# A change to a kernel

A Trainium2 kernel in raw Bass. Each change is traced through the code before it is run; then its result is given, and at the end why.

## The inputs

From the reference program:

~~~python
kernel_name = 'mk_xattn_ffn_d1_seqx_r8_71bc03'
~~~

The reference program's inputs, by name, type and shape:

~~~text
x: float32 [16, 128, 128]
ctx_1024: float32 [16, 128, 128]
L0_xattn_Wq: float32 [8, 64]
L0_xattn_bq: float32 [64]
L0_xattn_Wk: float32 [8, 64]
L0_xattn_bk: float32 [64]
L0_xattn_Wv: float32 [8, 64]
L0_xattn_bv: float32 [64]
L0_xattn_Wo: float32 [1024, 128]
L0_xattn_bo: float32 [128]
L0_ffn_router_w: float32 [128, 8]
L0_ffn_wv: float32 [8, 128, 512]
L0_ffn_sv: float32 [8, 1, 512]
L0_ffn_w: float32 [8, 128, 512]
L0_ffn_s: float32 [8, 1, 512]
L0_ffn_w1: float32 [8, 512, 128]
L0_ffn_s1: float32 [8, 1, 128]
~~~

## The kernel

This version passes the check below. Parts that the changes do not touch are left out, as marked.

~~~python
import math
from contextlib import ExitStack
import concourse.bass as bass
from concourse import mybir
ALU = mybir.AluOpType
ACT = mybir.ActivationFunctionType
AX_X = mybir.AxisListType.X
F32 = mybir.dt.float32
I32 = mybir.dt.int32
U32 = mybir.dt.uint32
P = 128
NT = 16
G = 4
NG = NT // G
H = 16
HD = 8
# ... lines 17 to 47 left out
def xattn_moe_kernel(nc, x, ctx, Wq, bq, Wk, bk, Wv, bv, Wo, bo, router_w, wv, sv, w, s, w1, s1, out):
    stack = ExitStack()
    with stack:
        def sb(name, shape, dt=F32):
            return stack.enter_context(nc.sbuf_tensor(name, shape, dt))
        def sem(name):
            return stack.enter_context(nc.semaphore(name))
        bank = [stack.enter_context(nc.psum_tensor(f"bank{i}", [P, 512], F32)) for i in range(8)]
# ... lines 56 to 70 left out
        ident = sb("ident", [P, P])
        ones = sb("ones", [P, P])
        before = sb("before", [P, P])
        head_mask = sb("head_mask", [P, H])
# ... lines 75 to 88 left out
        qT_rep = sb("qT_rep", [DK, H, HD])
# ... lines 90 to 93 left out
        bias_col = sb("bias_col", [P, 1])
        o_projT = sb("o_projT", [P, P])
        out_biasT = sb("out_biasT", [P, HD])
        q_proj = sb("q_proj", [P, HD + 1, H])
# ... lines 98 to 102 left out
        ctx_ig = sb("ctx_ig", [P, NT, HD, H])
# ... lines 104 to 110 left out
        qk = sb("qk", [P, 2, HD, H * H])
        neg_max = sb("neg_max", [P, 2, H])
        scoresT = sb("scoresT", [P, 2, P])
# ... lines 114 to 122 stand in the diff
        root_p = sb("root_p", [P, G])
        sum2 = sb("sum2", [P, NT])
# ... lines 125 to 196 left out
        ld_small, ld_wo, ld_bo, ld_router, ld_sv = (sem(n) for n in (
            "ld_small", "ld_wo", "ld_bo", "ld_router", "ld_sv"))
        ld_x = [sem(f"ld_x{g}") for g in range(NG)]
        ld_ctx = [sem(f"ld_ctx{g}") for g in range(NG)]
        ld_wv, ld_wg, ld_gs, ld_w1, ld_s1 = (sem(n) for n in ("ld_wv", "ld_wg", "ld_gs", "ld_w1", "ld_s1"))
        pool_set = sem("pool_set")
        setup_pe, setup_dve, setup_step = sem("setup_pe"), sem("setup_dve"), sem("setup_step")
        ln1_mv, ln1_rstd, ln1_shift = sem("ln1_mv"), sem("ln1_rstd"), sem("ln1_shift")
        ln1_eps, ln1_centre = sem("ln1_eps"), sem("ln1_centre")
        ln1_stats = sem("ln1_stats")
        ctx_turned = sem("ctx_turned")
        xn_ready, xnT_psum, xnT_ready = sem("xn_ready"), sem("xnT_psum"), sem("xnT_ready")
# ... lines 209 to 218 stand in the diff
            sem(n) for n in ("mv2_ready", "eps2_ready", "rstd2_ready", "centre2_ready", "shift2_ready"))
        xn2_ready, carry_ready, meta_ready = sem("xn2_ready"), sem("carry_ready"), sem("meta_ready")
        rows_ready, xn2T_psum, xn2T_ready, logits_psum = (
            sem(n) for n in ("rows_ready", "xn2T_psum", "xn2T_ready", "logits_psum"))
        logits_shifted, logits_exp, picked_ready, gates_ready, rank_psum, pos_ready = (
            sem(n) for n in ("logits_shifted", "logits_exp", "picked_ready", "gates_ready", "rank_psum", "pos_ready"))
        route_step = sem("route_step")
        scattered = [[sem(f"scattered{g}_{b}") for b in range(2)] for g in range(NG)]
        counts_psum, counts_read, table_step, early_ready, mid_ready, table_ready, spared = (
            sem(n) for n in ("counts_psum", "counts_read", "table_step", "early_ready", "mid_ready", "table_ready", "spared"))
        pool_table, left_ready = sem("pool_table"), sem("left_ready")
        prefilled = [sem(f"prefilled{g}") for g in range(NG)]
        xs_loaded = [sem(f"xs_loaded{b}") for b in range(XB)]
        y_sent = [sem(f"y_sent{b}") for b in range(XB)]
        xsT_psum, xsT_ready, gate_psum, val_psum = (
            sem(n) for n in ("xsT_psum", "xsT_ready", "gate_psum", "val_psum"))
        g_tile_ready, v_tile_ready = sem("g_tile_ready"), sem("v_tile_ready")
        act_ready, hid_ready, y_psum, yo_ready = (sem(n) for n in ("act_ready", "hid_ready", "y_psum", "yo_ready"))
# ... lines 237 to 239 left out
        got_rows = [sem(f"got_rows{n}") for n in range(len(CHUNKS))]
        pair_sum, fin_ready, stored = sem("pair_sum"), sem("fin_ready"), sem("stored")
# ... lines 242 to 254 stand in the diff
            t = g * G + (AHEAD + j - lag)
            if isinstance(t, int) and not 0 <= t < NT:
                return None
            return t, (AHEAD + j - lag) % 2
# ... lines 259 to 262 left out
        def group_at(g, j, lag):
            if (AHEAD + j - lag) % G:
                return None
            n = g + (AHEAD + j - lag) // G
            return None if isinstance(n, int) and not 0 <= n < NG else (n,)
# ... lines 268 to 273 left out
        def second_on(t):
            return not isinstance(t, int) or t >= 2
        def first_on(t):
            return not isinstance(t, int) or t >= 1
# ... lines 278 to 280 left out
        def values(eng, t, b, g0, g1):
            many = g1 - g0
            keys = ctx_sb[:, t, :].rearrange("p (g i) -> p g i", g=H)
            return eng.tensor_tensor(pv[:, b, g0:g1, :, :],
                                     probs[:, b, :, g0:g1].rearrange("p h g -> p g h").unsqueeze(3).to_broadcast([P, many, H, HD]),
                                     keys[:, g0:g1, :].unsqueeze(2).to_broadcast([P, many, H, HD]), ALU.mult)
# ... lines 287 to 291 left out
        def ffn_steps(eng, ffn, first, between=None, late=None):
            for k in range(first, XB):
# ... lines 294 to 315 left out
        def experts_of(eng, table, at, many):
            table(eng.tensor_tensor_scan(tile_end[:, :], ones[:, 0:E], n_tiles[:, :], 0.0, ALU.mult, ALU.add))
            table(eng.tensor_tensor(passed[:, 0:many, :], tile_no[:, 0:many, :],
                                    tile_end[:, :].unsqueeze(1).to_broadcast([P, many, E]), ALU.is_ge))
            table(eng.tensor_reduce(tile_e[:, at], passed[:, 0:many, :], AX_X, ALU.add))
            table(eng.tensor_scalar(w_off[:, at], tile_e[:, at], float(E - 1), float(F), ALU.min, ALU.mult))
            table(eng.tensor_scalar(s_off[:, at], tile_e[:, at], float(E - 1), float(P), ALU.min, ALU.mult))
        def jumps_of(eng, table, at, many):
            table(eng.tensor_tensor(jumps[:, 0:many, :], passed[:, 0:many, :],
                                    jump[:, :].unsqueeze(1).to_broadcast([P, many, E]), ALU.mult))
            table(eng.tensor_reduce(tile_row[:, at], jumps[:, 0:many, :], AX_X, ALU.add))
        def pair_of(n):
            t0, many = CHUNKS[n]
            first = t0 % G * P
            part = fin[:, t0 // G, first:first + many * P].rearrange("p (t d) -> p t d", t=many)
            return got_of(t0, many).rearrange("p t (k d) -> p t k d", k=TOP), part, x_sb[:, t0:t0 + many, :]
        twice = lambda w: w.unsqueeze(1).to_broadcast([w.shape[0], 2, DK])
        SMALL = ((q9[0:HD, :], Wq), (k9[0:HD, :], Wk), (q9[HD:HD + 1, :], bq.unsqueeze(0)),
                 (v9[0:HD, :].rearrange("p (a v) -> p a v", a=2), twice(Wv)), (k9[HD:HD + 1, :], bk.unsqueeze(0)),
                 (v9[HD:HD + 1, :].rearrange("p (a v) -> p a v", a=2), twice(bv.unsqueeze(0))))
        out_rows = out.rearrange("t p d -> p t d")
        with nc.Block() as block:
            @block.sync
            def _(sp):
# ... lines 340 to 364 left out
                for n in range(NG):
                    rows = blocks[:, n * G * P:(n + 1) * G * P, :].rearrange("e (p r) w -> p e (r w)", p=P)
                    sp.dma_start(rows, pad_rows[:, :, :].rearrange("p r w -> p (r w)").unsqueeze(1).to_broadcast([P, E, G * ROWW])).then_inc(
# ... lines 368 to 396 left out
                for level, end in enumerate((*COVER, SENT)):
                    for b in range(XB):
                        sp.wait_ge(y_sent[b], 16 * len(range(b, end, XB)))
# ... lines 400 to 407 left out
            def _(pool):
# ... lines 409 to 414 left out
                built(pool.memset(ident[:, :], 0.0))
                built(pool.affine_select(out=ident[:, :], in_=ident[:, :], compare_op=ALU.not_equal, fill=1.0,
                                         base=0, pattern=[[-1, P]], channel_multiplier=1))
                built(pool.memset(head_mask[:, :], SCALE))
                built(pool.affine_select(out=head_mask[:, :], in_=head_mask[:, :], compare_op=ALU.is_ge, fill=0.0,
                                         base=0, pattern=[[-HD, H]], channel_multiplier=1))
                built(pool.affine_select(out=head_mask[:, :], in_=head_mask[:, :], compare_op=ALU.is_ge, fill=0.0,
                                         base=HD - 1, pattern=[[HD, H]], channel_multiplier=-1))
# ... lines 423 to 444 left out
                for g in range(NG):
# ... lines 446 to 456 left out
                    pool.tensor_tensor(vtmp[:, at], mv[:, at, 0], rstd[:, at], ALU.mult).then_inc(ln1_centre, 1)
                    pool.wait_ge(ln1_centre, g + 1)
                    pool.tensor_tensor(shift[:, at], ones[:, at], vtmp[:, at], ALU.subtract).then_inc(ln1_shift, 1)
                def second_rstd(n, first=0, end=G, done=None):
                    done = n + 1 if done is None else done
                    at, of = slice(n * G + first, n * G + end), slice(first, end)
                    pool.wait_ge(mean2_ready, n * G + end)
                    pool.tensor_tensor(centre2[:, of], mv2[:, at, 0], root_p[:, of], ALU.mult).then_inc(centre2_ready, 1)
                    pool.wait_ge(mv2_ready, n * G + end)
                    pool.tensor_tensor(vtmp2[:, of], mv2[:, at, 1], eps[:, of], ALU.add).then_inc(eps2_ready, 1)
                    pool.wait_ge(eps2_ready, done)
                    pool.tensor_tensor(rstd2[:, of], vtmp2[:, of], minus_half[:, of], ALU.pow).then_inc(rstd2_ready, 1)
                    pool.wait_ge(rstd2_ready, done)
# ... lines 470 to 486 stand in the diff
                            if lag in to_send:
                                scatters(a[0], max([0] + [to_send[m] for m in to_send if m < lag]), to_send[lag])
                def scatters(n, first, end):
                    if first == 0:
# ... lines 491 to 495 left out
                    for m in range(first, end):
# ... lines 497 to 511 left out
                def left_table(after_mid):
# ... lines 513 to 518 left out
                    else:
                        table(pool.tensor_tensor(early[:, 0:E], early_end[:, 1:], early_end[:, 0:E], ALU.subtract))
                        table(pool.tensor_scalar(jump_left[:, :], early[:, 1:E + 1], float(P), float(REGION), ALU.mult, ALU.add))
# ... lines 522 to 527 left out
                second_rstd(NG - 1, 0, G - 1, NG)
                scatters(NG - 2, 2, 4)
                second_rstd(NG - 1, G - 1, G, NG + 1)
# ... lines 531 to 560 left out
            def _(act):
# ... lines 562 to 568 left out
                act.dma_start(out_bias[HD:HD + 1, :], bo.unsqueeze(0)).then_inc(ld_bo, 16)
                act.dma_start(sv_rows[:, :], sv.rearrange("e a (c p) -> (e a c) p", p=P)).then_inc(ld_sv, 16)
                act.dma_start(router[:, :], router_w).then_inc(ld_router, 16)
                def turn(g):
                    at = slice(g * G, g * G + G)
                    act.wait_ge(ld_ctx[g], 16)
                    nc.scalar.copy(ctx_ig[:, at, :, :],
                                   ctx_sb[:, at, :].rearrange("p t (h i) -> p t i h", h=H)).then_inc(ctx_turned, 1)
                def load_gelu():
                    nc.scalar.activation(pause_act[:, :], eps[:, 0:1], ACT.Gelu_apprx_tanh)
# ... lines 579 to 590 stand in the diff
                        if first_on(t):
                            act.wait_ge(s_psum, t)
                        nc.scalar.copy(scoresT[:, :, :].rearrange("p c t -> p (c t)"),
                                       bank[2][:, 0:2 * P]).then_inc(sT_ready, 1)
                    for n, turns in enumerate(((-1, 0), (-1, 3), (0, 0), (0, 1))):
# ... lines 596 to 602 stand in the diff
                    if a := tile_at(g, j, -2):
                        t, b = a
                        act.wait_ge(xnT_psum, t + 1)
                        if t >= G:
                            act.wait_ge(s_psum, t - (G - 1))
# ... lines 608 to 620 stand in the diff
                        act.wait_ge(ld_w1, 16)
                        act.wait_ge(sv_ready, 1)
                    first = sum(SHARES[n] for n in SHARES if n < now)
                    for c in range(first, first + SHARES[now]):
                        chunk = w1_sb[:, c * P:c * P + P]
                        nc.scalar.activation(chunk, chunk, ACT.Copy, scale=sv_col[:, c:c + 1]).then_inc(w1_scaled, 1)
                def first_normed(t):
                    if t % G == 0:
                        act.wait_ge(ln1_shift, t // G + 1)
                    if second_on(t):
# ... lines 631 to 644 stand in the diff
                                         accum_out=sum2[:, t:t + 1]).then_inc(x2_ready, 1)
                def second_mean(t):
                    act.wait_ge(x2_ready, t + 1)
                    nc.scalar.activation(mv2[:, t, 0:1], sum2[:, t:t + 1], ACT.Copy,
                                         scale=-float(P) ** -1.5).then_inc(mean2_ready, 1)
                def second_squares(t):
                    act.wait_ge(mean2_ready, t + 1)
                    nc.scalar.activation(squares[:, t % 2, :], x_sb[:, t, :], ACT.Square, scale=float(P) ** -0.5,
                                         bias=mv2[:, t, 0:1], accum_out=mv2[:, t, 1:2]).then_inc(mv2_ready, 1)
                def gates_in(n):
                    rows, gates = rows_of[set_of(n)], gates_of[set_of(n)]
                    act.wait_ge(gates_ready, n + 1)
                    nc.scalar.copy(rows[:, :, :, P + 1], gates[:, :, :]).then_inc(meta_ready, 1)
                def exponentials(t):
                    act.wait_ge(s_shifted, t + 1)
                    if second_on(t):
                        act.wait_ge(pv_pool, t - 1)
                        act.wait_ge(pv_dve, t - 1)
                    nc.scalar.activation(probs[:, t % 2, :, :], shifted[:, t % 2, :, :], ACT.Exp).then_inc(p_ready, 1)
                def normed(n, first=0, end=G, done=None):
                    act.wait_ge(shift2_ready, n + 1 if done is None else done)
                    act.wait_ge(rows_ready, (n + 1) * TOP)
                    act.wait_ge(xn2T_psum, n + 1)
                    for m in range(first, end):
                        t = n * G + m
                        nc.scalar.activation(xn2[:, m, :], x_sb[:, t, :], ACT.Identity, scale=rstd2[:, m:m + 1],
                                             bias=shift2[:, m:m + 1]).then_inc(xn2_ready, 1)
                def turned(n):
                    act.wait_ge(xn2T_psum, n + 2)
                    act.wait_ge(logits_psum, n + 1)
                    nc.scalar.copy(xn2T[:, :, :].rearrange("p t n -> p (t n)"), bank[6][:, :]).then_inc(xn2T_ready, 1)
                def rows_but_gates(n):
                    act.wait_ge(xn2_ready, n * G + G)
                    rows = rows_of[set_of(n)]
                    rows_i = rows[:, :, :, :].bitcast(I32)
                    if n == 2:
                        landed(act, 0)
                    for k in range(TOP):
                        nc.scalar.copy(rows[:, :, k, 0:P], xn2[:, :, :]).then_inc(rows_ready, 1)
                    nc.scalar.copy(rows_i[:, :, :, P], dest[:, bass.ds(n * G, G), :]).then_inc(meta_ready, 1)
# ... lines 685 to 687 left out
                def value_weights(t, c):
# ... lines 689 to 696 left out
                    if second_on(t):
                        act.wait_ge(val_psum, t - 1)
                    nc.scalar.copy(v_tile[:, c % 2, :], v_sb[:, bass.ds(at, F)]).then_inc(v_tile_ready, 1)
                def rows_turned(t, c):
                    act.wait_ge(xsT_psum, t + 1)
                    nc.scalar.copy(xsT[:, c % 2, :], bank[0][:, 0:P]).then_inc(xsT_ready, 1)
                def gelu(t, c):
                    act.wait_ge(gate_psum, t + 1)
                    if second_on(t):
# ... lines 706 to 712 left out
                    if a := ffn_tile(i, k, 1, (1,)):
                        gelu(*a[:2])
# ... lines 715 to 734 stand in the diff
                value_weights(1, 1)
                gelu(0, 0)
                second_mean(NT - 1)
                second_squares(NT - 1)
# ... lines 739 to 741 left out
                normed(NG - 1, 0, G - 1, NG)
# ... lines 743 to 745 left out
                normed(NG - 1, G - 1, G, NG + 1)
                rows_turned(4, 4)
                turned(NG - 1)
# ... lines 749 to 755 left out
                rows_but_gates(NG - 1)
# ... lines 757 to 759 left out
                gates_in(NG - 1)
# ... lines 761 to 765 left out
            def _(pe):
                pe.sem_inc(logits_psum, 1)
                pe.sem_inc(xn2T_psum, 1)
                def keep_warm(many, at=bank[7]):
                    for _ in range(many):
                        nc.tensor.matmul(at[:, 0:P], ident[:, :], ident[:, :], start=True, stop=True)
# ... lines 772 to 774 left out
                nc.tensor.transpose(bank[0][0:DK, 0:HD + 1], q9[:, :], ident[0:HD + 1, 0:HD + 1])
                nc.tensor.transpose(bank[0][0:DK, 16:17 + HD], k9[:, :], ident[0:HD + 1, 0:HD + 1])
                nc.tensor.transpose(bank[0][:, 32:33 + HD], v9[:, :], ident[0:HD + 1, 0:HD + 1]).then_inc(setup_pe, 1)
# ... lines 778 to 784 left out
                def value_product():
                    pe.wait_ge(ld_sv, 16)
                    nc.tensor.transpose(bank[6][:, 0:E * FC], sv_rows[:, :], ident[0:E * FC, 0:E * FC])
# ... lines 788 to 793 left out
                def value_turned():
                    pe.wait_ge(setup_dve, 4)
                    nc.tensor.transpose(bank[7][:, 0:P], o_projT[:, :], ident[:, :])
                    nc.tensor.transpose(bank[7][0:HD, P:2 * P], out_biasT[:, :], ident[:, :]).then_inc(setup_pe, 1)
                def step(g, j):
                    t_now = g * G + j
                    if a := tile_at(g, j, -1):
                        t, b = a
                        pe.wait_ge(xnT_ready, t + 1)
                        if second_on(t):
# ... lines 804 to 811 left out
                    if a := tile_at(g, j, -2):
                        t, b = a
                        pe.wait_ge(xn_ready, t + 1)
                        if first_on(t):
                            pe.wait_ge(xnT_ready, t)
                        nc.tensor.transpose(bank[0][:, 0:P], xn[:, b, :], ident[:, :]).then_inc(xnT_psum, 1)
                        if isinstance(t, int) and t < 2:
                            keep_warm(2)
                    if a := tile_at(g, j, 0):
                        t, b = a
                        if first_on(t):
                            pe.wait_ge(sT_ready, t)
                        pe.wait_ge(qk_ready, t + 1)
                        for c in range(2):
                            part = bank[2][:, c * P:(c + 1) * P]
                            for i in range(HD):
# ... lines 828 to 845 stand in the diff
                        for c in range(2):
# ... lines 847 to 856 stand in the diff
                        value_turned()
                    if isinstance(g, int) and (g, j) == (0, G - 1):
                        pe.wait_ge(ld_router, 16)
                def value_sum(t):
                    if not first_on(t):
                        pe.wait_ge(sv_ready, 1)
# ... lines 863 to 868 stand in the diff
                    if first_on(t):
                        pe.wait_ge(x2_ready, t)
                    for key in range(H):
                        if t == NT - 1 and key == H // 2:
                            pe.wait_ge(pv_dve, NT + 1)
                        mm = nc.tensor.matmul(bank[4][:, 0:P], pv[:, t % 2, key, :, :].rearrange("p h i -> p (h i)"), ident[:, :],
                                              start=(key == 0), stop=(key == H - 1), is_transpose=True)
                    mm.then_inc(zT_psum, 1)
                def output_sum(t):
                    pe.wait_ge(zT_ready, t + 1)
                    o = bank[4][:, P:2 * P]
                    nc.tensor.matmul(o, zT[:, t % 2, :], o_proj[:, :], start=True, stop=False)
                    nc.tensor.matmul(o, bias_col[:, :].to_broadcast([P, P]), ident[:, :], start=False, stop=False,
                                     is_transpose=True)
                    nc.tensor.matmul(o, ident[:, :], x_sb[:, t, :], start=False, stop=True).then_inc(o_psum, 1)
                def second_turn(n):
                    pe.wait_ge(xn2T_ready, n + 1)
                    for m in range(G):
                        pe.wait_ge(xn2_ready, n * G + (m + 1))
                        mm = nc.tensor.transpose(bank[6][:, m * P:m * P + P], xn2[:, m, :], ident[:, :])
                    mm.then_inc(xn2T_psum, 1)
                def router_product(n):
                    pe.wait_ge(xn2T_ready, n + 2)
                    pe.wait_ge(pos_ready, n + 1)
                    if n >= EARLY_G:
                        pe.wait_ge(counts_read, n - EARLY_G + 1)
                    for m in range(G):
                        mm = nc.tensor.matmul(bank[7][:, m * E:m * E + E], xn2T[:, m, :], router[:, :],
                                              start=True, stop=True)
                    mm.then_inc(logits_psum, 1)
                def places(n):
                    pe.wait_ge(picked_ready, n + 1)
                    rank = bank[7][:, 64:64 + G * E]
                    nc.tensor.matmul(rank, before[:, :], picked_at(n), start=True, stop=False)
                    nc.tensor.matmul(rank, ones[:, :], runs[:, :, 0:G].rearrange("p e t -> p t e"),
                                     start=False, stop=True).then_inc(rank_psum, 1)
# ... lines 905 to 917 left out
                    return pe.value_load(w_off[0:1, bass.ds(t, 1)], min_val=0, max_val=(E - 1) * F)
                def turn_rows(t, c, r):
# ... lines 920 to 925 stand in the diff
                    pe.wait_ge(v_tile_ready, t + 1)
                    pe.wait_ge(xsT_ready, t + 1)
                    if second_on(t):
# ... lines 929 to 941 left out
                def down(t, c):
# ... lines 943 to 948 left out
                    elif second_on(t):
# ... lines 950 to 956 left out
                def ffn(i, k):
# ... lines 958 to 960 left out
                        products(*a[:2], ahead=k + 1 < XB)
                    if a := ffn_tile(i, k, 0, (0,)):
# ... lines 963 to 974 stand in the diff
                products(0, 0)
                turn_rows(2, 2, 0)
# ... lines 977 to 982 left out
                second_turn(NG - 1)
                products(3, 3)
                router_product(NG - 1)
# ... lines 986 to 991 left out
                places(NG - 1)
                down(4, 4)
                ffn_steps(pe, ffn, 4, {5: lambda: counts(NG)})
                nc.tensor.matmul(bank[7][:, 0:LAST * P], ident[:, :], x_sb[:, DONE[-2]:, :].rearrange("p t d -> p (t d)"),
# ... lines 996 to 1004 left out
            def _(dve):
# ... lines 1006 to 1028 left out
                small(v.tensor_copy(qT_rep[:, :, :], bank[0][0:DK, 0:HD].unsqueeze(1).to_broadcast([DK, H, HD])))
                small(v.tensor_reduce(wq_sum[:, :], bank[0][0:DK, 0:HD], AX_X, ALU.add))
                small(v.tensor_scalar(bq_rep[:, :], bank[0][0:DK, HD:HD + 1].to_broadcast([DK, P]), wq_sum[:, 0:1], None,
# ... lines 1032 to 1042 left out
                small(v.tensor_tensor(q_proj[:, :, :], bank[1][:, 0:HD + 1].unsqueeze(2).to_broadcast([P, HD + 1, H]),
                                      head_mask[:, :].unsqueeze(1).to_broadcast([P, HD + 1, H]), ALU.mult))
                v.scalar_tensor_tensor(q_proj[:, :, :], bank[1][:, 16:17 + HD].unsqueeze(2).to_broadcast([P, HD + 1, H]),
                                       SCALE / P, q_proj[:, :, :], ALU.mult, ALU.add).then_inc(setup_dve, 1)
# ... lines 1047 to 1060 left out
                def step(g, j):
                    if a := tile_at(g, j, 0):
# ... lines 1063 to 1066 left out
                        if second_on(t):
                            dve.wait_ge(sT_psum, t - 1)
                        v.tensor_tensor(qk[:, b, :, :].rearrange("p i (h g) -> p i h g", h=H),
# ... lines 1070 to 1075 stand in the diff
                            for n in range(2, NG):
                                statistics(n)
# ... lines 1078 to 1091 stand in the diff
                    b = t % 2
                    dve.wait_ge(s_psum, t + 1)
                    scores = bank[3][:, 0:H * H].rearrange("p (h g) -> p h g", h=H)
                    v.tensor_reduce(neg_max[:, b, :], scores, AX_X, ALU.max, negate=True).then_inc(max_ready, 1)
                    dve.wait_ge(max_ready, t + 1)
                    if second_on(t):
# ... lines 1098 to 1117 stand in the diff
                    maxima(n)
                    ranked(n)
# ... lines 1120 to 1131 left out
                def ranked(n):
# ... lines 1133 to 1136 left out
                    v.tensor_tensor(pick[:, :, :, :], expert_col.unsqueeze(1).to_broadcast([P, TOP, G, E]),
                                    order[:, :, 0:TOP].rearrange("p t k -> p k t").unsqueeze(3).to_broadcast([P, TOP, G, E]),
# ... lines 1139 to 1143 left out
                    v.tensor_tensor_scan(runs[:, :, :].rearrange("p e t -> p (e t)"),
                                         keep[:, :, :].rearrange("p e t -> p (e t)"),
                                         picked_of[n % 2][:, :, :].rearrange("p e t -> p (e t)"),
                                         0.0, ALU.mult, ALU.add).then_inc(picked_ready, 1)
                    v.tensor_reduce(carry_at(n + 1), picked_of[n % 2][:, :, :], AX_X, ALU.add).then_inc(carry_ready, 1)
                def positions(n):
                    gates, pos = gates_of[set_of(n)], pos_of[set_of(n)]
                    if n == 2:
                        landed(dve, 0)
                    dve.wait_ge(rank_psum, n + 1)
                    dve.wait_ge(logits_exp, n + 1)
                    v.tensor_reduce(r_sum, r3[:, :, 0:E], AX_X, ALU.add).then_inc(route_step, 1)
                    rank = bank[7][:, 64:64 + G * E].rearrange("p (t e) -> p t e", t=G)
                    v.tensor_tensor(slot_of[:, :, :, :], pick[:, :, :, :],
                                    rank.unsqueeze(1).to_broadcast([P, TOP, G, E]), ALU.mult).then_inc(route_step, 1)
                    dve.wait_ge(route_step, n * CHAIN + 12)
                    v.reciprocal(r_inv, r_sum).then_inc(route_step, 1)
                    dve.wait_ge(route_step, n * CHAIN + 14)
                    v.tensor_reduce(place, slot_of[:, :, :, :], AX_X, ALU.add).then_inc(route_step, 1)
                    v.tensor_tensor(gates[:, :, :], r3[:, :, E:], wide(r_inv)([P, G, TOP]), ALU.mult).then_inc(gates_ready, 1)
                    dve.wait_ge(route_step, n * CHAIN + 15)
                    v.tensor_copy(pos[:, :, :], place).then_inc(pos_ready, 1)
                    dve.wait_ge(carry_ready, n + 1)
# ... lines 1167 to 1173 left out
                def early_counts():
                    dve.wait_ge(counts_psum, 1)
                    v.tensor_tensor(over[:, :, 0:most], in_bank.unsqueeze(2).to_broadcast([P, E, most]),
                                    tile_edges[:, :, 1:most + 1], ALU.is_ge).then_inc(counts_read, 1)
                def early_table():
                    at = slice(0, EARLY)
                    dve.wait_ge(counts_read, 1)
                    table(v.tensor_reduce(n_tiles[:, :], over[:, :, 0:most], AX_X, ALU.add))
                    table(v.tensor_scalar(jump[:, :], n_tiles[:, :], -float(P), float(REGION), ALU.mult, ALU.add))
                    experts_of(v, table, at, EARLY)
                    jumps_of(v, table, at, EARLY)
                    v.scalar_tensor_tensor(row_off[:, at], tile_no[:, at, 0], float(P), tile_row[:, at],
                                           ALU.mult, ALU.add).then_inc(early_ready, 1)
                middle, late = slice(EARLY, MID), slice(MID, TILES)
                def mid_table():
                    dve.wait_ge(counts_psum, 2)
                    dve.wait_ge(left_ready, 1)
                    v.tensor_tensor(over[:, :, 0:MID_G * G], in_bank.unsqueeze(2).to_broadcast([P, E, MID_G * G]),
# ... lines 1192 to 1194 left out
                    table(v.scalar_tensor_tensor(jump[:, :], n_tiles[:, :], -float(P), jump_left[:, :], ALU.mult, ALU.add))
# ... lines 1196 to 1198 left out
                    v.scalar_tensor_tensor(row_off[:, middle], left_no[:, 0:MIDDLE], float(P), tile_row[:, middle],
                                           ALU.mult, ALU.add).then_inc(mid_ready, 1)
# ... lines 1201 to 1203 left out
                def late_ends():
                    dve.wait_ge(counts_psum, 3)
                    dve.wait_ge(left_ready, 2)
                    table(v.tensor_tensor(over2[:, :, :, :].rearrange("p a e t -> p (a e) t"),
                                          bank[7][:, 128:128 + LEVELS * E].unsqueeze(2).to_broadcast([P, LEVELS * E, NT]),
                                          tile_edges[:, :, :].unsqueeze(1).to_broadcast([P, LEVELS, E, NT]), ALU.is_gt))
                    table(v.tensor_reduce(ends[:, :, :], over2[:, :, :, :], AX_X, ALU.add))
                    table(v.tensor_copy(early[:, E:LEVELS * E], flat(ends[:, 0:LEVELS - 1, :])))
                def late_tiles():
                    table(v.tensor_tensor(jump2[:, :, :], levels(early[:, 1:LEVELS * E + 1]), ends[:, :, :], ALU.subtract))
                    table(v.scalar_tensor_tensor(jump2[:, :, :], jump2[:, :, :], float(P), next_region[:, :, :], ALU.mult, ALU.add))
                    table(v.tensor_tensor(n_tiles2[:, :, :], ends[:, :, :], levels(early[:, 0:LEVELS * E]), ALU.subtract))
                    table(v.tensor_tensor_scan(tile_end2[:, :], ones[:, 0:LEVELS * E], flat(n_tiles2[:, :, :]), 0.0, ALU.mult, ALU.add))
                def late_passed():
                    table(v.tensor_tensor(passed2[:, :, :], tile_no[:, 0:LEFT, 0].unsqueeze(2).to_broadcast([P, LEFT, LEVELS * E]),
                                          tile_end2[:, :].unsqueeze(1).to_broadcast([P, LEFT, LEVELS * E]), ALU.is_ge))
                def late_experts():
                    table(v.tensor_reduce(laps[:, :], passed2[:, :, :], AX_X, ALU.add))
                    for a in range(1, LEVELS):
                        table(v.scalar_tensor_tensor(tile_e[:, late], passed2[:, :, a * E - 1], -float(E),
                                                     laps[:, :] if a == 1 else tile_e[:, late], ALU.mult, ALU.add))
                def late_offsets():
                    table(v.tensor_tensor(jumps2[:, :, :], passed2[:, :, :],
                                          flat(jump2[:, :, :]).unsqueeze(1).to_broadcast([P, LEFT, LEVELS * E]), ALU.mult))
                    table(v.tensor_scalar(w_off[:, late], tile_e[:, late], float(E - 1), float(F), ALU.min, ALU.mult))
                    table(v.tensor_scalar(s_off[:, late], tile_e[:, late], float(E - 1), float(P), ALU.min, ALU.mult))
                def late_rows():
                    table(v.tensor_reduce(tile_row[:, late], jumps2[:, :, :], AX_X, ALU.add))
                    v.scalar_tensor_tensor(row_off[:, late], left_no[:, :], float(P), tile_row[:, late],
                                           ALU.mult, ALU.add).then_inc(table_ready, 1)
                def gate_weights(t, c):
# ... lines 1235 to 1239 left out
                    if second_on(t):
                        dve.wait_ge(gate_psum, t - 1)
                    v.tensor_tensor(g_tile[:, c % 2, :], g_sb[:, bass.ds(at, F)], g_scale[:, bass.ds(at, F)],
                                    ALU.mult).then_inc(g_tile_ready, 1)
                def hidden(t, c):
                    dve.wait_ge(val_psum, t + 1)
                    dve.wait_ge(act_ready, t + 1)
                    if second_on(t):
                        dve.wait_ge(y_psum, t - 1)
                    v.tensor_tensor(hid[:, c % 2, :], bank[3 + c % 2][:, :], act_sb[:, c % 2, :],
                                    ALU.mult).then_inc(hid_ready, 1)
                def gated(t, c):
# ... lines 1252 to 1255 left out
                    v.scalar_tensor_tensor(yo[:, c % XB, :], y_bank(t, c)[:, 0:P], xs[:, c % XB, P + 1:P + 2],
                                           s1_sb[:, bass.ds(off, P)], ALU.mult, ALU.mult).then_inc(yo_ready, 1)
                def ffn(i, k):
# ... lines 1259 to 1261 left out
                        hidden(*a[:2])
                    if a := ffn_tile(i, k, 0, (0,)):
# ... lines 1264 to 1278 stand in the diff
                gate_weights(2, 2)
                hidden(1, 1)
# ... lines 1281 to 1293 left out
                positions(NG - 1)
# ... lines 1295 to 1336 left out
~~~

## The check

Each version is built for the chip and then run in the instruction-level simulator with its race detector on. The run must end, and the outputs must be finite and agree with the reference within bounds. A version can fail by a data race, a semaphore race, a deadlock, NaN or inf, wrong values, a read of memory that it has not written, or a refusal by the build. The simulator fills memory that was never written with NaN and refuses most reads of bytes that still belong to an earlier tile. The race detector takes semaphore waits and drains, with what follows from them, as order. Queue order serves between TensorE's matmuls and transposes, except in the row-tile case below; on another engine it does not order a compute instruction's write after an earlier compute instruction's read, whatever the distance. It also counts as data races, when nothing orders them, two engines on one PSUM bank and 32-partition quadrant, reads included; two matmuls from different row tiles of one tiling mode into one bank and quadrant; and two Pool instructions in which different Q7 cores both read or both write the same 16 partitions, the cores being counted from each operand's start partition. A wait on an engine's compute instruction covers its earlier compute instructions. Most reads of SBUF or PSUM bytes last written under another tensor's name are refused, padding included.

## Change 1, to the kernel above

~~~diff
--- before.py
+++ after.py
@@ -114,9 +114,10 @@
         shifted = sb("shifted", [P, 2, H, H])
         probs = sb("probs", [P, 2, H, H])
         rowsum = sb("rowsum", [P, 2, H])
-        rowinv = sb("rowinv", [P, 2, H])
+        rowinv = sb("rowinv", [P, 2, H, HD])
         pv = sb("pv", [P, 2, H, H, HD])
         zT = sb("zT", [P, 2, P])
+        invT = sb("invT", [P, 2, P])
         mv2 = sb("mv2", [P, NT, 2])
         vtmp2 = sb("vtmp2", [P, G])
         centre2 = sb("centre2", [P, G])
@@ -209,10 +210,11 @@
         q_psum, qk_ready = sem("q_psum"), sem("qk_ready")
         sT_psum, sT_ready = sem("sT_psum"), sem("sT_ready")
         s_psum, max_ready, s_shifted = sem("s_psum"), sem("max_ready"), sem("s_shifted")
-        p_ready, sum_ready, inv_ready, p_normed = (sem(n) for n in ("p_ready", "sum_ready", "inv_ready", "p_normed"))
+        p_ready, sum_ready, inv_ready = (sem(n) for n in ("p_ready", "sum_ready", "inv_ready"))
         pv_pool, pv_dve = sem("pv_pool"), sem("pv_dve")
         zT_psum, zT_ready, o_psum, x2_ready = (sem(n) for n in ("zT_psum", "zT_ready", "o_psum", "x2_ready"))
         sv_ready, bias_psum = sem("sv_ready"), sem("bias_psum")
+        inv_psum, invT_ready = sem("inv_psum"), sem("invT_ready")
         w1_scaled = sem("w1_scaled")
         mean2_ready = sem("mean2_ready")
         mv2_ready, eps2_ready, rstd2_ready, centre2_ready, shift2_ready = (
@@ -242,13 +244,15 @@
         cleared, tokens_set, token_step, whose_ready, kept_psum = (
             sem(n) for n in ("cleared", "tokens_set", "token_step", "whose_ready", "kept_psum"))
         POOL_SET, EPS_SET = 17, 8
-        SHARES = {3: 4, 6: 8, 7: 6, 10: 8, 11: 6}
+        SHARES = {3: 4, 4: 4, 6: 6, 7: 4, 8: 4, 10: 6, 11: 4}
         assert sum(SHARES.values()) == E * FC
         AHEAD = 2
         POOL_KEYS = 11
         NORM, LOGITS, PLACES = 6, 7, 8
         EARLY_TABLE = EARLY_G * G + 3
-        POOL_TILES = NT - 2
+        POOL_TILES = NT - 1
+        def first_key(t):
+            return POOL_KEYS if t < POOL_TILES else 0
         def sends(n):
             return {9: 2, 10: 3, 11: 5, 12: G * TOP} if n < EARLY_G - 1 else {9: 2, 11: G * TOP}
         def tile_at(g, j, lag):
@@ -470,17 +474,18 @@
                     pool.wait_ge(centre2_ready, done)
                     pool.tensor_tensor(shift2[:, of], centre2[:, of], rstd2[:, of], ALU.mult).then_inc(shift2_ready, 1)
                 def step(g, j):
-                    if a := group_at(g, j, NORM):
-                        second_rstd(a[0])
                     a = tile_at(g, j, 1)
                     if a and a[0] < POOL_TILES:
                         t, b = a
                         if t % G == 0:
                             pool.wait_ge(ld_ctx[t // G], 16)
-                        pool.wait_ge(p_normed, t + 1)
+                        pool.wait_ge(p_ready, t + 1)
+                        pool.wait_ge(pv_dve, t + 1)
                         if second_on(t):
                             pool.wait_ge(zT_psum, t - 1)
                         values(pool, t, b, 0, POOL_KEYS).then_inc(pv_pool, 1)
+                    if a := group_at(g, j, NORM):
+                        second_rstd(a[0])
                     for lag in range(PLACES + 1, PLACES + 1 + G):
                         if a := group_at(g, j, lag):
                             to_send = sends(a[0])
@@ -579,12 +584,8 @@
                 def step(g, j):
                     if a := tile_at(g, j, 1):
                         exponentials(a[0])
-                    if a := tile_at(g, j, 3):
-                        residual(a[0])
-                        second_mean(a[0])
-                        second_squares(a[0])
-                    if a := group_at(g, j, LOGITS):
-                        normed(a[0], G // 2)
+                    if a := group_at(g, j, PLACES):
+                        turned(a[0])
                     if a := tile_at(g, j, 0):
                         t, b = a
                         act.wait_ge(sT_psum, t + 1)
@@ -596,7 +597,15 @@
                         if (g, j) == turns:
                             turn(n)
                     if a := group_at(g, j, LOGITS):
-                        turned(a[0])
+                        normed(a[0], 0, G // 2)
+                    if a := tile_at(g, j, 3):
+                        residual(a[0])
+                        second_mean(a[0])
+                        second_squares(a[0])
+                    if a := group_at(g, j, LOGITS):
+                        normed(a[0], G // 2)
+                    if a := tile_at(g, j, 2):
+                        inverse_turned(a[0])
                     if a := group_at(g, j, PLACES):
                         logits_exponentials(a[0])
                         rows_but_gates(a[0])
@@ -608,13 +617,9 @@
                         nc.scalar.copy(xnT[:, quarter_of(j, -2), :], bank[0][:, 0:P]).then_inc(xnT_ready, 1)
                     if g * G + j in SHARES:
                         value_scales(g * G + j)
-                    if a := group_at(g, j, NORM):
-                        normed(a[0], 0, G // 2)
-                    if a := tile_at(g, j, 2):
-                        z_turned(a[0])
                     if a := tile_at(g, j, -3):
                         first_normed(a[0])
-                    if a := group_at(g, j, PLACES):
+                    if a := group_at(g, j, PLACES + 1):
                         gates_in(a[0])
                 def value_scales(now):
                     if now == min(SHARES):
@@ -631,14 +636,11 @@
                         act.wait_ge(xnT_psum, t - 1)
                     nc.scalar.activation(xn[:, t % 2, :], x_sb[:, t, :], ACT.Identity, scale=rstd[:, t:t + 1],
                                          bias=shift[:, t:t + 1]).then_inc(xn_ready, 1)
-                def z_turned(t):
-                    if t == 0:
-                        act.wait_ge(bias_psum, 1)
-                        nc.scalar.copy(bias_col[:, :], bank[6][:, 64:65])
-                    act.wait_ge(zT_psum, t + 1)
+                def inverse_turned(t):
+                    act.wait_ge(inv_psum, t + 1)
                     if second_on(t):
-                        act.wait_ge(o_psum, t - 1)
-                    nc.scalar.copy(zT[:, t % 2, :], bank[4][:, 0:P]).then_inc(zT_ready, 1)
+                        act.wait_ge(zT_ready, t - 1)
+                    nc.scalar.copy(invT[:, t % 2, :], bank[0][:, P:2 * P]).then_inc(invT_ready, 1)
                 def residual(t):
                     act.wait_ge(o_psum, t + 1)
                     nc.scalar.activation(x_sb[:, t, :], bank[4][:, P:2 * P], ACT.Copy,
@@ -715,20 +717,21 @@
                 first_normed(0)
                 for t in STEADY:
                     step(t // G, t % G)
-                rows_but_gates(NG - 2)
                 exponentials(NT - 1)
+                turned(NG - 2)
                 residual(NT - 3)
                 second_mean(NT - 3)
                 second_squares(NT - 3)
+                inverse_turned(NT - 2)
+                rows_but_gates(NG - 2)
                 logits_exponentials(NG - 2)
-                z_turned(NT - 2)
                 residual(NT - 2)
                 second_mean(NT - 2)
                 second_squares(NT - 2)
-                gates_in(NG - 2)
+                inverse_turned(NT - 1)
                 value_weights(0, 0)
                 load_gelu()
-                z_turned(NT - 1)
+                gates_in(NG - 2)
                 rows_turned(0, 0)
                 residual(NT - 1)
                 rows_turned(1, 1)
@@ -828,18 +831,18 @@
                                 mm = nc.tensor.matmul(part, qk[:, b, i, c * P:(c + 1) * P], ident[:, :],
                                                       start=(i == 0), stop=(i == HD - 1), is_transpose=True)
                         mm.then_inc(sT_psum, 1)
-                    if a := group_at(g, j, LOGITS):
-                        second_turn(a[0])
+                    if a := group_at(g, j, PLACES + 1):
+                        places(a[0])
+                    if a := tile_at(g, j, 3):
+                        output_sum(a[0])
+                    if a := group_at(g, j, PLACES):
+                        router_product(a[0])
                     if a := tile_at(g, j, 0):
                         t, b = a
                         if first_on(t):
                             pe.wait_ge(s_shifted, t)
                         nc.tensor.matmul(bank[3][:, 0:H * H], xnT[:, quarter_of(j, 0), :],
                                          q_proj[:, HD, :].unsqueeze(2).to_broadcast([P, H, H]), start=True, stop=False)
-                    if a := group_at(g, j, PLACES):
-                        places(a[0])
-                    if a := tile_at(g, j, 2):
-                        value_sum(a[0])
                     if a := tile_at(g, j, 0):
                         t, b = a
                         pe.wait_ge(sT_ready, t + 1)
@@ -847,10 +850,10 @@
                             mm = nc.tensor.matmul(bank[3][:, c * P:(c + 1) * P], scoresT[:, c, :], ident[:, :],
                                                   start=False, stop=(c == 1), is_transpose=True)
                         mm.then_inc(s_psum, 1)
+                    if a := tile_at(g, j, 2):
+                        value_sum(a[0])
                     if a := group_at(g, j, LOGITS):
-                        router_product(a[0])
-                    if a := tile_at(g, j, 2):
-                        output_sum(a[0])
+                        second_turn(a[0])
                     if t_now == EARLY_TABLE:
                         counts(EARLY_G)
                     if isinstance(g, int) and (g, j) == (-1, 3):
@@ -863,6 +866,11 @@
                         pe.wait_ge(ld_bo, 16)
                         nc.tensor.matmul(bank[6][:, 64:65], out_bias[:, :], ones[0:HD + 1, 0:1],
                                          start=True, stop=True).then_inc(bias_psum, 1)
+                    pe.wait_ge(inv_ready, t + 1)
+                    if first_on(t):
+                        pe.wait_ge(invT_ready, t)
+                    nc.tensor.transpose(bank[0][:, P:2 * P], rowinv[:, t % 2, :, :].rearrange("p h i -> p (h i)"),
+                                        ident[:, :]).then_inc(inv_psum, 1)
                     pe.wait_ge(pv_dve, t + 1)
                     if t < POOL_TILES:
                         pe.wait_ge(pv_pool, t + 1)
@@ -920,6 +928,8 @@
                     pe.wait_ge(xs_loaded[c % XB], uses(r, c) * 16)
                     if first_on(t):
                         pe.wait_ge(xsT_ready, t)
+                    else:
+                        pe.wait_ge(invT_ready, NT)
                     nc.tensor.transpose(bank[0][:, 0:P], xs[:, c % XB, 0:P], ident[:, :]).then_inc(xsT_psum, 1)
                 def products(t, c, ahead=True, halves=(0, 1)):
                     pe.wait_ge(g_tile_ready, t + 1)
@@ -963,12 +973,14 @@
                         down(*a[:2])
                 for t in STEADY:
                     step(t // G, t % G)
+                output_sum(NT - 3)
+                router_product(NG - 2)
                 value_sum(NT - 2)
                 places(NG - 2)
                 output_sum(NT - 2)
                 keep_warm(9, bank[5])
+                value_sum(NT - 1)
                 counts(MID_G)
-                value_sum(NT - 1)
                 turn_rows(0, 0, 0)
                 output_sum(NT - 1)
                 turn_rows(1, 1, 0)
@@ -1070,6 +1082,8 @@
                                         q_bank(b)[:, 0:P].rearrange("p (i h) -> p i h", i=HD).unsqueeze(3).to_broadcast([P, HD, H, H]),
                                         ctx_ig[:, t, :, :].unsqueeze(2).to_broadcast([P, HD, H, H]),
                                         ALU.mult).then_inc(qk_ready, 1)
+                    if a := tile_at(g, j, 3):
+                        z_scaled(a[0])
                     if a := tile_at(g, j, 1):
                         if a[0] == 0:
                             projection_parts()
@@ -1078,14 +1092,14 @@
                         maximum(a[0])
                         if a[0] == 1:
                             output_projection()
+                    if a := group_at(g, j, PLACES + 1):
+                        positions(a[0])
+                    if a := tile_at(g, j, 2):
+                        sums(a[0])
+                    if a := tile_at(g, j, 1):
+                        value_share(a[0], first_key(a[0]))
                     if a := group_at(g, j, PLACES):
                         choices(a[0])
-                    if a := tile_at(g, j, 2):
-                        value_share(a[0])
-                    if a := tile_at(g, j, 1):
-                        normalise(a[0])
-                    if a := group_at(g, j, PLACES):
-                        positions(a[0])
                     if g * G + j == EARLY_TABLE + 1:
                         early_counts()
                 def maximum(t):
@@ -1098,20 +1112,28 @@
                         dve.wait_ge(p_ready, t - 1)
                     v.tensor_tensor(shifted[:, b, :, :], scores,
                                     neg_max[:, b, :].unsqueeze(2).to_broadcast([P, H, H]), ALU.add).then_inc(s_shifted, 1)
-                def value_share(t, first=POOL_KEYS, end=H):
-                    dve.wait_ge(p_normed, t + 1)
+                def value_share(t, first, end=H):
+                    dve.wait_ge(p_ready, t + 1)
                     if second_on(t):
                         dve.wait_ge(zT_psum, t - 1)
                     values(v, t, t % 2, first, end).then_inc(pv_dve, 1)
-                def normalise(t):
+                def sums(t):
                     b = t % 2
                     dve.wait_ge(p_ready, t + 1)
                     v.tensor_reduce(rowsum[:, b, :], probs[:, b, :, :], AX_X, ALU.add).then_inc(sum_ready, 1)
                     dve.wait_ge(sum_ready, t + 1)
-                    v.reciprocal(rowinv[:, b, :], rowsum[:, b, :]).then_inc(inv_ready, 1)
-                    dve.wait_ge(inv_ready, t + 1)
-                    v.tensor_tensor(probs[:, b, :, :], probs[:, b, :, :],
-                                    rowinv[:, b, :].unsqueeze(2).to_broadcast([P, H, H]), ALU.mult).then_inc(p_normed, 1)
+                    if second_on(t):
+                        dve.wait_ge(zT_psum, t - 1)
+                    v.reciprocal(rowinv[:, b, :, :], rowsum[:, b, :].unsqueeze(2).to_broadcast([P, H, HD])).then_inc(inv_ready, 1)
+                def z_scaled(t):
+                    if t == 0:
+                        dve.wait_ge(bias_psum, 1)
+                        v.tensor_copy(bias_col[:, :], bank[6][:, 64:65])
+                    dve.wait_ge(zT_psum, t + 1)
+                    dve.wait_ge(invT_ready, t + 1)
+                    if second_on(t):
+                        dve.wait_ge(o_psum, t - 1)
+                    v.tensor_tensor(zT[:, t % 2, :], bank[4][:, 0:P], invT[:, t % 2, :], ALU.mult).then_inc(zT_ready, 1)
                 def wide(x):
                     return x.unsqueeze(2).to_broadcast
                 def choices(n):
@@ -1264,15 +1286,18 @@
                         gated(*a[:2])
                 for t in STEADY:
                     step(t // G, t % G)
-                value_share(NT - 2, 0)
                 maximum(NT - 1)
+                z_scaled(NT - 3)
+                sums(NT - 2)
+                early_table()
                 choices(NG - 2)
-                normalise(NT - 1)
-                early_table()
-                positions(NG - 2)
+                sums(NT - 1)
+                z_scaled(NT - 2)
                 value_share(NT - 1, 0, H // 2)
                 value_share(NT - 1, H // 2)
+                positions(NG - 2)
                 gate_weights(0, 0)
+                z_scaled(NT - 1)
                 gate_weights(1, 1)
                 mid_table()
                 hidden(0, 0)
~~~

### Trace

1. Hunks, in order.
 - `rowinv` grows to [P,2,H,HD], `invT` is new.
 - `p_normed` goes; `inv_psum` and `invT_ready` arrive.
 - `SHARES` is re-split, `POOL_TILES` = 15, `first_key` is added.
 - Pool: `values` waits `p_ready` and `pv_dve`, and runs before `second_rstd`.
 - ACT: `turned`, both `normed` halves and `gates_in` move; `z_turned` becomes `inverse_turned` (bank 0, columns P:2P, to `invT`); the tail is reordered.
 - PE: `places`, `output_sum`, `router_product`, `value_sum` and `second_turn` move; a transpose of `rowinv` goes into bank 0; `turn_rows` gains a wait; the tail is reordered.
 - DVE: `normalise` becomes `sums`, `z_scaled` is new, `value_share` is a step earlier, `positions` a step later.

2. Indices. With step s = g*G+j, `tile_at` gives s+2-lag. The tails need STEADY to end at s=13, so the last steady tiles are 15 (lag 0), 14 (lag 1), 13 (lag 2), 12 (lag 3). The tails add `maximum(15)`, `sums(14)`, `sums(15)`, `z_scaled(13..15)`, `output_sum(13..15)`, `value_sum(14)`, `value_sum(15)`. Each tile is covered once. Groups: LOGITS at s=4n+5, PLACES at 4n+6, PLACES+1 at 4n+7; n=2 reaches LOGITS at 13 and the rest is in the tails. SHARES: 4+4+6+4+4+6+4 = 32, as the old split gave.

3. Arithmetic. `pv[key,h,i]` now holds unnormalised exponentials times values. `rowinv[h,i]` = 1/`rowsum[h]`; its transpose has rows (h i) and token columns, matching bank 4 columns 0:P. One PSUM and one SBUF input on VectorE is legal. Normalising after the key sum gives the same value.

4. Does the inverse transpose meet ACT's `xnT` copy in bank 0? At step s PE's xn transpose of tile s+4 waits `xnT_ready` s+4, so copy s+3 is over before the inverse of tile s. ACT's copy of s+4 follows `inverse_turned(s)`, which waits `inv_psum` s+1. At s=12 there is no xn transpose, but lag -1 with t=15 waits `xnT_ready` 16, so copy 15 is done. Later inverses wait `invT_ready` t. In the other direction, transpose s+4 waits for copy s+3, which follows `inverse_turned(s-1)` on ACT. The first `turn_rows` waits `invT_ready` 16. Every crossing has its wait.

5. Bank 4. `z_scaled(t)` waits `zT_psum` t+1; `output_sum(t)` waits `zT_ready` t+1; `residual(t)` waits `o_psum` t+1; `value_sum(t+1)` waits `x2_ready` t+1 and follows `output_sum(t)` on PE. The tail keeps output 13, value 14, output 14, value 15, output 15. The accesses form a chain.

6. Is `probs` overwritten while `sums` reads it? `exponentials(t)` waits `pv_dve` t-1, but `value_share(t-2)` now precedes `sums(t-2)`, so that wait does not cover the reduction. The other wait, `s_shifted` t+1, comes from `maximum(t)` at DVE step t-1, while `sums(t-2)` ran at step t-2. The count covers it. For t=15, `sums(13)` in step 13 precedes the tail `maximum(15)`.

7. Other reuse.
 - `rowsum[b]`: the reduce of t must follow the reciprocal of t-2 on DVE, which queue order does not give. `z_scaled(t-1)` earlier in step t waits `zT_psum` t, and that `value_sum` waited `inv_ready` t. In the tail, `z_scaled(13)` precedes `sums(14)` and `sums(15)`, proving reciprocals up to 13.
 - `rowinv[b]`: the reciprocal waits `zT_psum` t-1, after the PE read of t-2.
 - `invT[b]`: `inverse_turned` waits `zT_ready` t-1.
 - `zT[b]`: `z_scaled` waits `o_psum` t-1.
 - `pv[b]`: both writers wait `zT_psum` t-1. Pool writes keys 0 to 10, DVE 11 to 15; tile 15 is all DVE, with `pv_dve` 16 then 17 = NT+1.

8. `bias_col` is now written by DVE before `zT_ready` 1; `output_sum(0)` waits that count. The read of bank 6 waits `bias_psum`, and `second_turn(0)` comes only at step 5.

9. Does `counts(EARLY_G)` collide with the later `positions` in bank 7? At s=4·EARLY_G+3 PE runs `places`, then `value_sum(s)`, then `counts`. DVE runs `positions` before `sums(s)`, and `value_sum(s)` waits `inv_ready` s+1 from `sums(s)`. The rank read is therefore finished. For `counts(MID_G)`, DVE's `positions(2)` follows both `value_share(15)` calls, so `pv_dve` 17 does not cover it. The body of `counts` is left out. In the old order no printed wait before that call covered `positions(2)` either, so any ordering would lie in the unseen lines; the printed lines show no race.

10. Deadlock, middle step s. DVE `z_scaled(s-1)` needs step s-1 results; `maximum(s+1)` needs PE step s-1; ACT `exponentials(s+1)` follows; `turned` needs `second_turn` of s-1; PE `router_product` needs `turned`; `sums(s)` needs `places`, issued earlier on PE, and `logits_exp` from ACT step s-1; `value_sum(s)` needs `sums(s)` and Pool step s-1; `inverse_turned(s)` needs that transpose. Pool's `values(s+1)` needs DVE step s, and `normed` at 4n+5 needs Pool step 4n+4, whose squares are from ACT step 4n+4. Pool scatters at 4n+7 need `gates_in` of that step, which does not need Pool to go further.

11. Deadlock, tail. PE `output_sum(13)` needs `z_scaled(13)`; `router_product(2)` needs `turned(2)`; `value_sum(14)` needs `sums(14)` and `residual(13)`; `places(2)` needs `choices(2)`; `output_sum(14)` needs `z_scaled(14)`, which needs `inverse_turned(14)`, placed before ACT's `logits_exponentials(2)`. `value_sum(15)` needs `residual(14)`, `sums(15)` and both shares, all ahead of `positions(2)`. `inverse_turned(15)` then opens `turn_rows(0)`. `gates_in(2)` needs `positions(2)`, which waits on `places(2)` and `logits_exp` 3, both earlier. No cycle appears.

12. Bank 3: the first score matmul still waits `s_shifted` t, and the transposes wait `sT_ready` t+1. SBUF growth is 896+1024 bytes per partition, small.

13. Weighing: the riskiest new access is the inverse transpose into bank 0 beside `xnT`; `xnT_ready` on PE and `inv_psum` on ACT close it, s=12 included. The remaining doubt is the hidden body of `counts`. The forecast is a pass.

Verdict before the run: it passes the check (chance of passing: 82 in 100).

### Result

The version passed the check. It also gave the right result on a Trainium2 chip.

## Why change 1 passed

A near version failed with a data race:

~~~text
PsumBankConflict: PSUM bank conflict (core 0): Activation READ(bank0) and the earlier PE WRITE(bank0) both use PSUM bank 0, partitions 0-31, and nothing orders them: the earlier instruction is PE instruction #735 and engine Activation is only synchronized with PE instructions through #717.
Prior Instruction I-3375 :  PE Matmult wait:S[xs_loaded0]>=16 out=[dt.float32@bank0_set:[[512, 128], [1, 128]]] in=[dt.float32@ident_set:[[128, 128], [1, 128]], dt.float32@xs_set:[[2340, 128], [1, 128]]] start_tensor_calc=True stop_tensor_calc=True is_transpose=True tile_size=(128, 128) tile_position=(0, 0)  update:S[xsT_psum]++1
[cut]
~~~

From that version to this one:

~~~diff
--- before.py
+++ after.py
@@ -929,4 +929,6 @@
                     if first_on(t):
                         pe.wait_ge(xsT_ready, t)
+                    else:
+                        pe.wait_ge(invT_ready, NT)
                     nc.tensor.transpose(bank[0][:, 0:P], xs[:, c % XB, 0:P], ident[:, :]).then_inc(xsT_psum, 1)
                 def products(t, c, ahead=True, halves=(0, 1)):
~~~

The place most easily broken is bank 0 where attention ends and the expert phase begins. This change makes ACT a late reader there: `inverse_turned(NT - 1)` copies `bank[0][:, P:2 * P]` to `invT`. PE's `turn_rows(0, 0, 0)` then writes `bank[0][:, 0:P]`. The columns differ, but the bank and quadrants do not.

`first_on(0)` is false, so without the `else` that transpose waits only for its rows. The near version shows this: PE #735 carries just `wait:S[xs_loaded0]>=16`, and ACT's bank 0 read is synchronized with PE only through #717. #717 is likely the tile 15 inverse transpose, and the read likely `inverse_turned(NT - 1)`; the message does not print the second instruction.

`pe.wait_ge(invT_ready, NT)` closes it. The count reaches 16 only when the last of 16 inverse copies completes, and that last copy follows every `xnT` copy on ACT. Later `turn_rows` calls wait `xsT_ready`.

Before the change, ACT's late copy, `z_turned`, read bank 4, so the printed code had no such read in bank 0.

The deciding rule is the check's: two engines on one PSUM bank and quadrant need an order, reads included. The Trainium skill's PSUM page says such an overlap is a hardware error with wrong data. The near version on a chip: not run.

The trace in hindsight. The forecast was right. Step 4 decided it: "The first `turn_rows` waits `invT_ready` 16" is the very line whose absence makes the near version fail. It gives the line without working through ACT's tail, and step 13 puts the `xnT` crossing first, though it cites the inverse transpose in the same bank.

Recounted: steps 4n+5, 4n+6 and 4n+7 for the groups, 32 shares, `pv_dve` 17, growth of 896 and 1024 bytes.

Step 2 inferred the end of `STEADY` from the tails. Step 9 left `counts(MID_G)` against `positions(NG - 2)` in bank 7 to unprinted lines; the passing run settles that doubt for the simulator.

To carry over. When a change gives an engine a new read of a PSUM bank, check the first write to that bank in the next phase, especially where a guard such as `first_on` skips the usual wait; disjoint columns do not separate the two.
